# A change to a kernel

A Trainium2 kernel in raw Bass. Each change is traced through the code before it is run; then its result is given, and at the end why.

## The inputs

From the reference program:

~~~python
kernel_name = 'mk_hybrid_d1_jaxref_r4_aa5c6a'
~~~

The reference program's inputs, by name, type and shape:

~~~text
L0_attn_a_x: float32 [4, 1024, 256]
L0_attn_a_M_init: float32 [256, 256]
L0_attn_a_eta_w: float32 [256]
L0_attn_a_eta_b: float32 [1]
L0_attn_a_alpha_w: float32 [256]
L0_attn_a_alpha_b: float32 [1]
L0_attn_a_gate_w: float32 [256]
L0_attn_a_gate_b: float32 [1]
L0_attn_a_vg_w1: float32 [256, 256]
L0_attn_a_vg_w2: float32 [256, 256]
L0_attn_b_Wqkv: float32 [768, 256]
L0_attn_b_bqkv: float32 [768]
L0_attn_b_Wo: float32 [256, 256]
L0_attn_b_bo: float32 [256]
L0_ffn_gate_w: float32 [8, 256]
L0_ffn_w_gate: float32 [8, 256, 352]
L0_ffn_w_up: float32 [8, 256, 352]
L0_ffn_w_down: float32 [8, 352, 256]
L0_ffn_sw_gate: float32 [256, 352]
L0_ffn_sw_up: float32 [256, 352]
L0_ffn_sw_down: float32 [352, 256]
L0_ffn_shared_gate_w: float32 [1, 256]
~~~

## The kernel

This version passes the check below. Parts that the changes do not touch are left out, as marked.

~~~python
import concourse.bass as bass
from concourse import mybir
from contextlib import ExitStack
F32 = mybir.dt.float32
I32 = mybir.dt.int32
U32 = mybir.dt.uint32
BF16 = mybir.dt.bfloat16
ALU = mybir.AluOpType
ACT = mybir.ActivationFunctionType
AX = mybir.AxisListType
P = 128
B, S, D = 4, 1024, 256
# ... lines 13 to 34 left out
def ffn_phase(nc, tag, X, stats, ident, ones, work, W, weights_loaded, xn_d, ys, store=None):
# ... lines 36 to 38 left out
    with ctx:
# ... lines 40 to 95 left out
        ps = [ctx.enter_context(nc.psum_tensor(f"{tag}_ps{i}", [P, 512], F32)) for i in range(8)]
# ... lines 97 to 210 left out
        def _(act):
# ... lines 212 to 238 left out
            def step(n, n0, u, k, i=0):
# ... lines 240 to 242 left out
                before = n0 + u - 1
                if NA <= before and (k == "routed" or before < LAST):
                    j = before - NA
# ... lines 246 to 257 left out
        def _(dve):
# ... lines 259 to 345 left out
            def one_hots(i):
                c = slice(i * PIECE, (i + 1) * PIECE)
# ... lines 348 to 445 left out
        def _(pe):
            def transpose_rows(bank, u):
                for k in range(KD):
                    last = nc.tensor.transpose(bank[:, k * P:(k + 1) * P], src[u][:, k * P:(k + 1) * P], ident[:, :])
# ... lines 450 to 491 left out
            def gate_up(n, u, e):
# ... lines 493 to 497 left out
                for half, (bank, done) in enumerate(((psG, g_done), (psU, u_done))):
                    for k in range(KD):
                        last = nc.tensor.matmul(bank[u][:, 0:I], srcT[u][:, k, :],
# ... lines 501 to 510 left out
            def down(n, u, e, before):
                pe.wait_ge(hidT_ready, n + 1)
                if before == "shared":
                    pe.wait_ge(d_used, n)
                elif before == "routed":
                    pe.wait_ge(y_ready, n - NA)
                elif before == "late":
# ... lines 518 to 562 left out
def memory_phase(nc, tag, X, x_loaded, stats, ident, ones, work, m0T, w1T, w2T, weights_loaded, rates_w, rates_b, gate_w, gate_b, later_loads):
# ... lines 564 to 566 left out
    with ctx:
# ... lines 568 to 604 left out
        ps = [ctx.enter_context(nc.psum_tensor(f"{tag}_ps{i}", [P, 512], F32)) for i in range(8)]
        psO = [ps[0:2], ps[2:4]]; psU = ps[4:6]; psE = ps[6]; psF = ps[7]
# ... lines 607 to 652 left out
        def _(act):
            nc.scalar.preload_act_table(ACT.Sqrt)
            def scales(b):
                tiles = slice(b * TB, (b + 1) * TB)
# ... lines 657 to 690 left out
            def step(tq, v, first=False):
# ... lines 692 to 695 left out
                for o in range(KD):
                    act.wait_ge(o_done, t * KD + (o + 1))
                    nc.scalar.copy(y[q][:, o, :, c, :], psO[c][o][:, 0:B * XC].rearrange("p (b x) -> p b x", b=B)[:, :, 0:CHUNK]
# ... lines 699 to 710 left out
        def _(dve):
# ... lines 712 to 714 left out
            def scales(b):
                tiles = slice(b * TB, (b + 1) * TB)
# ... lines 717 to 816 left out
            def step(tq, v, no_result, first=False):
# ... lines 818 to 821 left out
                for o in range(KD):
                    out = psO[v % 2][o][:, 0:B * XC].rearrange("p (b c) -> p b c", b=B)
# ... lines 824 to 895 left out
        def _(pe):
# ... lines 897 to 941 left out
            def first_memory(t, v, o):
                for k in range(KD):
                    nc.tensor.matmul(psO[v % 2][o][:, 0:B * XC], m0T[:, k, o * P:(o + 1) * P],
# ... lines 945 to 953 left out
                                     start=(k == 0), stop=False, skip_group_check=True)
            def result_outputs(tq, v, i):
                q = 0 if v >= 2 else 1
                b = v % 2 * 2 + i
                pe.wait_ge(y_scaled, tq * 4 + (2 if v >= 2 else 0))
                for o in range(KD):
                    last = nc.tensor.matmul(psF[:, o * P:(o + 1) * P], y[q][:, o, b, :, :].rearrange("p c s -> p (c s)"),
                                            ident[:, :], start=False, stop=(o == KD - 1), skip_group_check=True)
                last.then_inc(f_done, 1)
            def step(tq, v, no_result, first=False, last_step=False):
                t = tq * 4 + v
                q, c = v // 2, v % 2
                if not first:
                    pe.wait_ge(Erow_ready, t)
                for o in range(KD):
                    nc.tensor.matmul(psO[v % 2][o][:, 0:B * XC], Erow[:, o * P:(o + 1) * P],
                                     G[:, t, :, :].rearrange("p b c -> p (b c)"), start=False, stop=True).then_inc(o_done, 1)
                if not last_step:
                    if not first:
                        pe.wait_ge(ye_ready, t)
                    first_memory(t + 1, v + 1, 0)
                pe.wait_ge(y_copied, t * KD + KD)
                if not first:
                    pe.wait_ge(n2_ready, t)
                for j in range(KD):
                    for o in range(KD):
                        last = nc.tensor.matmul(psU[j][:, 0:B * CHUNK], w1T[:, o, j * P:(j + 1) * P],
                                                y[q][:, o, :, c, :], start=(o == 0), stop=(o == KD - 1))
                    last.then_inc(u_done, 1)
                if not last_step:
                    first_memory(t + 1, v + 1, 1)
                if not no_result:
                    result_hidden(tq, v, 0)
                    result_outputs(tq, v, 0)
                pe.wait_ge(hs_ready, t * KD + KD)
                for o in range(KD):
                    for j in range(KD):
                        last = nc.tensor.matmul(psE[:, o * B:(o + 1) * B], w2s[:, j, o * P:(o + 1) * P], hs[:, j, :],
                                                start=(j == 0), stop=(j == KD - 1))
                last.then_inc(e_done, 1)
                if not no_result:
                    result_hidden(tq, v, 1)
                pe.wait_ge(ET_ready, t + 1)
                for o in range(KD):
                    last = nc.tensor.matmul(psE[0:ROWS, D + o * P:D + (o + 1) * P], ET[:, o, :, :].rearrange("p t b -> p (t b)"),
                                            ident[:, :], start=True, stop=True)
                last.then_inc(ER_done, 1)
                pe.wait_ge(prods_ready, t + 1)
                nc.tensor.matmul(psU[1][:, 256:256 + 2 * B], ones[:, :], prods[:, :, :].rearrange("p q b -> p (q b)"),
                                 start=True, stop=True).then_inc(pq_done, 1)
                if not no_result:
                    result_outputs(tq, v, 1)
            for o in range(KD):
                first_memory(0, 0, o)
            for v in range(4):
                step(0, v, v < 2, v == 0)
            with pe.Fori(1, NC // 4 - 1) as tq:
                for v in range(4):
                    step(tq, v, False)
            for v in range(4):
                step(NC // 4 - 1, v, False, False, v == 3)
            for v in range(2):
                for i in range(2):
                    result_hidden(NC // 4, v, i)
                    result_outputs(NC // 4, v, i)
HEADS, HD = 16, 16
GROUP = 4
NG = HEADS // GROUP
CT = 4
CW = CT * P
NCH = TOKENS // CW
QT = S // P
HALF = 512
Q_PARTS = [0, 0, 0, 1, 1, 2]
K_PARTS = [0, 1, 2, 0, 1, 0]
KROWS = len(Q_PARTS) * HD
MROWS = KROWS + 3
VC = HD + 1
UNITS = QT * GROUP
SLOTS = 2 * QT
# ... lines 1034 to 1039 stand in the diff
        self.ks = [sb(f"ks{g}", [MROWS, GROUP, S], BF16) for g in range(NG)]
        self.va = [sb(f"va{g}", [P, QT, GROUP * VC]) for g in range(NG)]
        self.mx = [sb(f"mx{v}", [P, UNITS]) for v in range(2)]
        self.mxr = sb("mxr", [P, QT * GROUP])
        self.zeros = sb("zeros", [P, QT * GROUP])
        self.mx3 = sb("mx3", [P, QT, GROUP, 3], BF16)
        self.mxT = [sb(f"mxT{v}", [GROUP * 3, S], BF16) for v in range(2)]
        self.loaded = [sem(f"loaded{g}") for g in range(NG)]
        self.v_loaded = [sem(f"v_loaded{g}") for g in range(NG)]
        self.unit_done = sem("unit_done")
        self.unit_used = sem("unit_used")
        self.mx_ready = sem("mx_ready")
        self.mxT_done = sem("mxT_done")
        self.mxT_ready = sem("mxT_ready")
        self.mx_rows = [sem(f"mx_rows{g}") for g in range(NG)]
        self.rows_ready = sem("rows_ready")
def following(b, g):
    return (b, g + 1) if g + 1 < NG else (b + 1, 0)
def before(b, g, n):
    return b * (NG * n) + g * n
def load_group(sp, a, b, g, qk_d, v_d):
    for dst, w, parts in ((a.qs, 0, Q_PARTS), (a.ks, 1, K_PARTS)):
        for i, part in enumerate(parts):
            sp.dma_start(dst[g][i * HD:(i + 1) * HD, :, :],
                         qk_d[w, part, b, g * GROUP * HD:(g + 1) * GROUP * HD, :]
                         .rearrange("(r d) t -> d r t", d=HD)).then_inc(a.loaded[g], 16)
    sp.dma_start(a.va[g][:, :, :], v_d[b, g, :, :, :]).then_inc(a.v_loaded[g], 16)
def by_columns(nc, out, stationary, moving):
    for j in range(0, P, 32):
        last = nc.tensor.matmul(out[j:j + 32, :], stationary[:, j:j + 32], moving, start=True, stop=True,
                                tile_position=(0, j), skip_group_check=True)
    return last
def maximum_products(nc, a, bank, g, v):
    q, r = divmod(v, GROUP)
    for h in range(2):
        product = by_columns(nc, bank[:, h, :], a.qs[g][0:KROWS, r, q * P:(q + 1) * P],
                             a.ks[g][0:KROWS, r, h * HALF:(h + 1) * HALF])
    return product
def maximum_reduction(nc, a, bank, g, v):
    return nc.vector.tensor_reduce(a.mx[g % 2][:, v:v + 1], bank[:, :, :].rearrange("p h k -> p (h k)"), AX.X, ALU.max)
def maximum_parts(nc, pool, a, g, found):
    pool.wait_ge(*found)
    mx = a.mx[g % 2]
    part = lambda i: a.mx3[:, :, :, i].rearrange("p q r -> p (q r)")
    nc.gpsimd.tensor_tensor(part(0), mx[:, :], a.zeros[:, :], ALU.add)
    pool.drain()
    nc.gpsimd.tensor_tensor(a.mxr[:, :], mx[:, :], part(0), ALU.subtract)
    pool.drain()
    nc.gpsimd.tensor_copy(part(1), a.mxr[:, :])
    pool.drain()
    nc.gpsimd.tensor_tensor(part(2), a.mxr[:, :], part(1), ALU.subtract).then_inc(a.mx_ready, 1)
def maxima_rows(nc, pe, a, bank, identb, b, g, v, bank_free):
    pe.wait_ge(a.mx_ready, before(b, g, 1) + 1)
    if bank_free is not None:
        pe.wait_ge(*bank_free)
    for q in range(QT // 2):
        last = nc.tensor.matmul(bank[0:GROUP * 3, q * P:(q + 1) * P],
                                a.mx3[:, v * (QT // 2) + q, :, :].rearrange("p r c -> p (r c)"),
                                identb[:, :], start=True, stop=True)
    last.then_inc(a.mxT_done, 1)
def maxima_out(nc, act, a, bank, b, g, v):
    act.wait_ge(a.mxT_done, before(b, g, 2) + (v + 1))
    nc.scalar.copy(a.mxT[g % 2][:, v * HALF:(v + 1) * HALF], bank[0:GROUP * 3, :]).then_inc(a.mxT_ready, 1)
def place_rows(sp, a, b, g):
    sp.wait_ge(a.mxT_ready, before(b, g, 2) + 2)
    for r in range(GROUP):
        sp.dma_start(a.qs[g][KROWS:MROWS, r, :], a.mxT[g % 2][r * 3:(r + 1) * 3, :]).then_inc(a.mx_rows[g], 16)
def attention_phase(nc, tag, X, stats, ident, identb, wqk, wv, bqk, bv, bo, weights_loaded, qk_d, v_d, O):
    ctx = ExitStack()
    sems = []
    ctx.callback(release, nc, sems)
    with ctx:
        sb = lambda n, s, d=F32: ctx.enter_context(nc.sbuf_tensor(f"{tag}_{n}", s, d))
        sem = lambda n: new_semaphore(nc, sems, f"{tag}_{n}")
        a = HandedOn(sb, sem)
        qkv_phase(nc, f"{tag}_qkv", X, stats, ident, identb, wqk, wv, bqk, bv, bo, weights_loaded, a, qk_d, v_d)
        scores_phase(nc, f"{tag}_scores", ident, identb, a, qk_d, v_d, O)
def qkv_phase(nc, tag, X, stats, ident, identb, wqk, wv, bqk, bv, bo, weights_loaded, a, qk_d, v_d):
    ctx = ExitStack()
    sems = []
    ctx.callback(release, nc, sems)
    with ctx:
# ... lines 1122 to 1129 left out
        vt = [[sb(f"vt{u}{j}", [P, HEADS, VC]) for j in range(CT)] for u in range(2)]
        ps = [ctx.enter_context(nc.psum_tensor(f"{tag}_ps{i}", [P, 512], F32)) for i in range(6)]
        psT, psQ, psV = ps[0:2], ps[2:4], ps[4:6]
        psS = ctx.enter_context(nc.psum_tensor(f"{tag}_psS", [P, 2, HALF], F32))
# ... lines 1134 to 1148 left out
        def _(sp):
            for c in range(NCH):
# ... lines 1151 to 1156 left out
                for j in range(CT):
                    sp.wait_ge(v_ready, c * CT + j + 1)
                    sp.dma_start(v_d[b, :, :, half * CT + j, :].rearrange("g p c -> p g c"),
                                 vt[u][j][:, :, :].rearrange("p (g h) c -> p g (h c)", g=NG)).then_inc(v_stored[u], 16)
# ... lines 1161 to 1166 left out
                if 1 <= c < 1 + NG:
# ... lines 1168 to 1172 left out
        def _(pool):
            nc.gpsimd.memset(a.zeros[:, :], 0.0).then_inc(a.rows_ready, 1)
            pool.wait_ge(a.rows_ready, 1)
            for g in range(NG):
# ... lines 1177 to 1222 left out
        def _(dve):
            nc.vector.memset(eps[:, :], EPS)
            for u in range(2):
                for j in range(CT):
                    nc.vector.memset(vt[u][j][:, :, HD:VC], 1.0)
# ... lines 1228 to 1273 left out
                last.then_inc(T_done, 1)
            def maxima(c, i):
                for g, v in early_maxima(c, i):
                    if v == 0:
                        pe.wait_ge(a.loaded[g], 16 * 2 * len(Q_PARTS))
                    if (g, v) != (0, 0):
                        pe.wait_ge(a.unit_used, g * UNITS + v)
                    maximum_products(nc, a, psS, g, v).then_inc(a.unit_done, 1)
            rows_in(0)
            pe.wait_ge(*weights_loaded)
            for c in range(NCH):
                u = c % 2
                pe.wait_ge(xT_ready, c + 1)
                for m in range(NM):
                    if c * NM + m >= 2:
                        pe.wait_ge(rest_ready, c * NM + m - 1)
                    for k in range(KD):
                        last = nc.tensor.matmul(psQ[m % 2][:, :], wqk[:, k, m * P:(m + 1) * P], xT[u][:, k, :],
                                                start=(k == 0), stop=(k == KD - 1))
                    last.then_inc(qk_done, 1)
                    maxima(c, m)
                if c == NCH - 1:
                    for v in range(2):
                        maxima_rows(nc, pe, a, psT[v], identb, 0, 0, v, None)
                if c + 1 < NCH:
                    rows_in(c + 1)
                for j in range(CT):
                    if c * CT + j >= 2:
                        pe.wait_ge(v_ready, c * CT + j - 1)
                    for k in range(KD):
                        last = nc.tensor.matmul(psV[j % 2][:, 0:D], xT[u][:, k, j * P:(j + 1) * P], wv[:, k, :],
                                                start=(k == 0), stop=(k == KD - 1))
                    last.then_inc(v_done, 1)
                    maxima(c, NM + j)
def taken_along(b, g, s):
    nb, ng = following(b, g)
    first = (s + LEAD) % SLOTS * SHARE
    if s >= SLOTS - LEAD:
        nb, ng = following(nb, ng)
    return nb, ng, range(first, first + SHARE) if in_range(nb, ng) else ()
def in_range(b, g):
    return not (isinstance(b, int) and b >= B)
MAX_T = (SLOTS - LEAD, SLOTS - LEAD + 1)
SUMS_T = (2, QT + 2)
def units_before(b, g, s):
    uses = lambda g, s: len(taken_along(b, g, s)[2]) + (s in SUMS_T)
    here = sum(uses(gg, x) for gg in range(g) for x in range(SLOTS)) + sum(uses(g, x) for x in range(s))
    return b * (NG * (UNITS + len(SUMS_T))) + here, here % 2
def exps_of(b, g):
    uses = []
    for s in range(SLOTS):
        uses += [(s, r) for r in range(GROUP)]
        if s in MAX_T and in_range(*following(b, g)):
            uses.append(MAX_T.index(s))
    return uses
def scores_phase(nc, tag, ident, identb, a, qk_d, v_d, O):
    ctx = ExitStack()
    sems = []
    ctx.callback(release, nc, sems)
    with ctx:
        sb = lambda n, s, d=F32: ctx.enter_context(nc.sbuf_tensor(f"{tag}_{n}", s, d))
        sem = lambda n: new_semaphore(nc, sems, f"{tag}_{n}")
        qs, ks, va, loaded, v_loaded = a.qs, a.ks, a.va, a.loaded, a.v_loaded
        mxT_ready, mx_rows = a.mxT_ready, a.mx_rows
        pt = [sb(f"pt{v}", [P, GROUP, HALF]) for v in range(2)]
        osb = [sb(f"osb{h}", [P, HALF]) for h in range(2)]
        rden = [sb(f"rden{h}", [P, QT // 2, GROUP]) for h in range(2)]
        psS = [ctx.enter_context(nc.psum_tensor(f"{tag}_psS{h}", [P, 2, HALF], F32)) for h in range(2)]
        psE = [ctx.enter_context(nc.psum_tensor(f"{tag}_psE{h}", [P, HALF], F32)) for h in range(E_BANKS)]
        psO = ctx.enter_context(nc.psum_tensor(f"{tag}_psO", [P, HALF], F32))
        psO_cleared = sem("psO_cleared")
        s_done = sem("s_done"); s_used = sem("s_used")
        e_done = sem("e_done"); p_ready = sem("p_ready"); pv_done = sem("pv_done")
        o_ready = sem("o_ready")
        EARLY = 4
        exps_before = lambda b, g, s, r: before(b, g, SLOTS * GROUP) + (s * GROUP + r)
        block = ctx.enter_context(nc.Block())
        @block.sync
        def _(sp):
            def group(b, g, last):
# ... lines 1354 to 1360 stand in the diff
                    group(b, g, False)
            for g in range(NG):
                group(B - 1, g, True)
        @block.gpsimd
        def _(pool):
            def parts(b, g):
                maximum_parts(nc, pool, a, following(b, g)[1], (s_used, units_before(b, g, SLOTS - LEAD)[0]))
            with pool.Fori(0, B - 1) as b:
                for g in range(NG):
                    parts(b, g)
            for g in range(NG - 1):
                parts(B - 1, g)
        @block.scalar
        def _(act):
            nc.scalar.preload_act_table(ACT.Exp)
            def exps(b, g, s, r, first=False):
# ... lines 1377 to 1397 stand in the diff
                        maxima_out(nc, act, a, psE[exps_of(b, g).index(v) % E_BANKS], *following(b, g), v)
            slots(0, 0, range(EARLY), first=True)
            with act.Fori(0, B - 1) as b:
                for g in range(NG):
                    slots(b, g, range(EARLY, SLOTS))
                    slots(*following(b, g), range(EARLY))
            for g in range(NG):
                slots(B - 1, g, range(EARLY, SLOTS), last=g == NG - 1)
                if g + 1 < NG:
                    slots(B - 1, g + 1, range(EARLY))
            sums_out(B - 1, NG - 1, 1)
        @block.vector
        def _(dve):
            nc.vector.memset(psO[:, :], 0.0).then_inc(psO_cleared, 1)
            def divide(b, g, h, use, bank):
                dve.wait_ge(s_done, use + 1)
                view = psS[bank][:, 0, :].rearrange("p (t r c) -> p t r c", r=GROUP, c=32)
                nc.vector.reciprocal(rden[h][:, :, :], view[:, :, :, HD])
                dve.drain()
                tiles = bass.ds(b * QT + h * (QT // 2), QT // 2)
                nc.vector.tensor_tensor(O[:, tiles, g * GROUP * HD:(g + 1) * GROUP * HD]
                                        .rearrange("p t (r c) -> p t r c", c=HD), view[:, :, :, 0:HD],
                                        rden[h][:, :, :, None].to_broadcast([P, QT // 2, GROUP, HD]),
                                        ALU.mult).then_inc(s_used, 1)
            def slots(b, g, which, first=False):
                for s in which:
                    use, bank = units_before(b, g, s)
                    nb, ng, which_max = taken_along(b, g, s)
                    for v in which_max:
                        dve.wait_ge(s_done, use + 1)
                        maximum_reduction(nc, a, psS[bank], ng, v).then_inc(s_used, 1)
                        use, bank = use + 1, 1 - bank
                    if s == SUMS_T[0] and not first:
                        divide(*(b, g - 1) if g else (b - 1, NG - 1), 1, use, bank)
                    elif s == SUMS_T[0]:
                        dve.wait_ge(s_done, use + 1)
                        dve.drain().then_inc(s_used, 1)
                    if s == SUMS_T[1]:
                        divide(b, g, 0, use, bank)
            slots(0, 0, range(EARLY), first=True)
            with dve.Fori(0, B - 1) as b:
                for g in range(NG):
                    slots(b, g, range(EARLY, SLOTS))
                    slots(*following(b, g), range(EARLY))
            for g in range(NG):
                slots(B - 1, g, range(EARLY, SLOTS))
                if g + 1 < NG:
                    slots(B - 1, g + 1, range(EARLY))
            use, bank = units_before(B - 1, NG - 1, SLOTS)
            divide(B - 1, NG - 1, 1, use, bank)
        @block.tensor
        def _(pe):
            def bank_of_exps(b, g, use, first=False):
                uses = exps_of(b, g)
                if use < E_BANKS:
                    if not first:
                        pe.wait_ge(p_ready, before(b, g, SLOTS * GROUP) + (use - E_BANKS + 1))
                elif isinstance(uses[use - E_BANKS], tuple):
                    pe.wait_ge(p_ready, exps_before(b, g, *uses[use - E_BANKS]) + 1)
                else:
                    pe.wait_ge(mxT_ready, before(*following(b, g), 2) + (uses[use - E_BANKS] + 1))
                return psE[use % E_BANKS]
            def scores(b, g, s, r, first=False):
                half, kt = divmod(s, QT)
# ... lines 1462 to 1477 stand in the diff
                if not (first and use < 2):
                    pe.wait_ge(s_used, use - 1)
                maximum_products(nc, a, psS[bank], ng, v).then_inc(s_done, 1)
            def sums_T(b, g, h, use, bank):
                pe.wait_ge(o_ready, before(b, g, 2) + (h + 1))
                pe.wait_ge(s_used, use - 1)
                for q in range(QT // 2):
                    last = nc.tensor.transpose(psS[bank][:, 0, q * P:(q + 1) * P], osb[h][:, q * P:(q + 1) * P], ident[:, :])
                last.then_inc(s_done, 1)
            def slots(b, g, which, first=False, last=False):
                nb, ng = following(b, g)
                pb, pg = (b, g - 1) if g else (b - 1, NG - 1)
                for s in which:
                    use, bank = units_before(b, g, s)
                    mb, mg, units = taken_along(b, g, s)
                    if s == 0:
# ... lines 1494 to 1513 stand in the diff
                        pe.wait_ge(s_used, use - 1)
                        pe.drain().then_inc(s_done, 1)
                    if s == SUMS_T[1]:
                        sums_T(b, g, 0, use, bank)
                    if s in MAX_T and not last:
                        v = MAX_T.index(s)
                        maxima_rows(nc, pe, a, bank_of_exps(b, g, exps_of(b, g).index(v)), identb, nb, ng, v, None)
            pe.wait_ge(psO_cleared, 1)
            slots(0, 0, range(EARLY), first=True)
            with pe.Fori(0, B - 1) as b:
                for g in range(NG):
                    slots(b, g, range(EARLY, SLOTS))
                    slots(*following(b, g), range(EARLY))
            for g in range(NG):
# ... lines 1528 to 1534 stand in the diff
    ctx = ExitStack()
    sems = []
    ctx.callback(release, nc, sems)
    with ctx:
        sb = lambda n, s, d=F32: ctx.enter_context(nc.sbuf_tensor(f"{tag}_{n}", s, d))
        sem = lambda n: new_semaphore(nc, sems, f"{tag}_{n}")
        o = [sb(f"o{u}", [P, D]) for u in range(4)]
        oT = [sb(f"oT{u}", [P, KD, P]) for u in range(2)]
        psT = [ctx.enter_context(nc.psum_tensor(f"{tag}_psT{u}", [P, 512], F32)) for u in range(2)]
        psY = [ctx.enter_context(nc.psum_tensor(f"{tag}_psY{u}", [P, 512], F32)) for u in range(2)]
        o_copied = sem("o_copied"); T_done = sem("T_done"); oT_ready = sem("oT_ready"); y_done = sem("y_done"); y_used = sem("y_used")
        block = ctx.enter_context(nc.Block())
        @block.scalar
        def _(act):
            def rows_out(t, u):
                act.wait_ge(T_done, t + 1)
                nc.scalar.copy(oT[u % 2][:, :, :].rearrange("p k t -> p (k t)"), psT[u % 2][:, 0:D]).then_inc(oT_ready, 1)
            for u in range(4):
                nc.scalar.copy(o[u][:, :], O[:, u, :]).then_inc(o_copied, 1)
            with act.Fori(0, NT // 4 - 1) as tt:
                for u in range(4):
                    rows_out(tt * 4 + u, u)
                    nc.scalar.copy(o[u][:, :], O[:, tt * 4 + (u + 4), :]).then_inc(o_copied, 1)
            for u in range(4):
                rows_out(NT - 4 + u, u)
        @block.vector
        def _(dve):
            with dve.Fori(0, NT // 4) as tt:
                for u in range(4):
                    t = tt * 4 + u
                    dve.wait_ge(y_done, t + 1)
                    nc.vector.tensor_tensor(X[:, t, :], X[:, t, :], psY[u % 2][:, 0:D], ALU.add).then_inc(y_used, 1)
                    dve.wait_ge(y_used, t + 1)
                    nc.vector.bn_stats(stats[:, t, :], X[:, t, :])
        @block.tensor
        def _(pe):
            def transposes(t, u, first=False):
                pe.wait_ge(o_copied, t + 1)
                if not first:
                    pe.wait_ge(oT_ready, t - 1)
                for k in range(KD):
                    last = nc.tensor.transpose(psT[u % 2][:, k * P:(k + 1) * P], o[u][:, k * P:(k + 1) * P], ident[:, :])
                last.then_inc(T_done, 1)
            def product(t, u, first=False):
                pe.wait_ge(oT_ready, t + 1)
                if not first:
                    pe.wait_ge(y_used, t - 1)
                for k in range(KD):
                    last = nc.tensor.matmul(psY[u % 2][:, 0:D], oT[u % 2][:, k, :], wo[:, k, :],
                                            start=(k == 0), stop=(k == KD - 1))
                last.then_inc(y_done, 1)
            transposes(0, 0, True)
            pe.wait_ge(*weights_loaded)
            for t in range(3):
                transposes(t + 1, t + 1, t == 0)
                product(t, t, t < 2)
            with pe.Fori(0, NT // 4 - 1) as tt:
                for u in range(4):
                    t = tt * 4 + (3 + u)
                    transposes(t + 1, u)
                    product(t, (3 + u) % 4)
            product(NT - 1, 3)
def memory_moe_attention_moe_kernel(nc, x, m0T, w1T, w2T, rates_w, rates_b, gate_w, gate_b,
                                    gate_up, down_a, down_b, router, wqk, wv, wo, bqk, bv, bo, out):
    ctx = ExitStack()
    with ctx:
        def alloc(where, name, shape, dtype=F32):
            return where.enter_context(nc.sbuf_tensor(name, shape, dtype))
        X = alloc(ctx, "X", [P, NT, D])
        stats = alloc(ctx, "stats", [P, NT, 6])
        ident = alloc(ctx, "ident", [P, P]); identb = alloc(ctx, "identb", [P, P], BF16)
        ones = alloc(ctx, "ones", [P, P])
        work = alloc(ctx, "work", [P, NT, D])
        W = {"router": alloc(ctx, "W_router", [P, KD, E + 1])}
        Wqk = alloc(ctx, "Wqk", [P, KD, 2 * D]); Wv = alloc(ctx, "Wv", [P, KD, D])
        Bqk = alloc(ctx, "Bqk", [P, 2 * KD]); Bv = alloc(ctx, "Bv", [P, D]); Bo = alloc(ctx, "Bo", [P, D])
        xn_d = nc.dram_tensor("normalised_rows", [TOKENS, D], F32).ap()
        ys = nc.dram_tensor("expert_rows", [ROWS_ALL + SLOTS_ALL, D], F32).ap()
        qk_d = nc.dram_tensor("query_key_parts", [2, 3, B, D, S], BF16).ap()
        v_d = nc.dram_tensor("values", [B, NG, P, QT, GROUP * VC], F32).ap()
# ... lines 1615 to 1622 left out
        with first_half:
# ... lines 1624 to 1639 left out
            with nc.Block() as block:
                @block.sync
                def _(sp):
                    for q, loaded in enumerate(x_loaded):
                        tiles = slice(q * NT // len(x_loaded), (q + 1) * NT // len(x_loaded))
# ... lines 1645 to 1723 left out
~~~

## The check

Each version is built for the chip and then run in the instruction-level simulator with its race detector on. The run must end, and the outputs must be finite and agree with the reference within bounds. A version can fail by a data race, a semaphore race, a deadlock, NaN or inf, wrong values, a read of memory that it has not written, or a refusal by the build. The simulator fills memory that was never written with NaN and refuses most reads of bytes that still belong to an earlier tile.

## Change 1, to the kernel above

~~~diff
--- before.py
+++ after.py
@@ -1034,6 +1034,7 @@
 SHARE = UNITS // SLOTS
 LEAD = 4
 E_BANKS = 3
+PV_COLS = HALF // 2
 class HandedOn:
     def __init__(self, sb, sem):
         self.qs = [sb(f"qs{g}", [MROWS, GROUP, S], BF16) for g in range(NG)]
@@ -1354,7 +1355,7 @@
                 if not (last and g == NG - 1):
                     place_rows(sp, a, *following(b, g))
                 if not last:
-                    sp.wait_ge(pv_done, before(b, g, SLOTS) + SLOTS)
+                    sp.wait_ge(pv_done, before(b, g, 2 * SLOTS) + 2 * SLOTS)
                     load_group(sp, a, b + 1, g, qk_d, v_d)
             with sp.Fori(0, B - 1) as b:
                 for g in range(NG):
@@ -1377,21 +1378,19 @@
                 use = exps_of(b, g).index((s, r))
                 act.wait_ge(e_done, exps_before(b, g, s, r) + 1)
                 if not first:
-                    act.wait_ge(pv_done, before(b, g, SLOTS) + (s - 1))
+                    act.wait_ge(pv_done, before(b, g, 2 * SLOTS) + 2 * (s - 1))
                 nc.scalar.activation(pt[s % 2][:, r, :], psE[use % E_BANKS][:, :], ACT.Exp,
                                      scale=HD ** -0.5).then_inc(p_ready, 1)
             def sums_out(b, g, h):
-                act.wait_ge(pv_done, before(b, g, SLOTS) + (h + 1) * QT)
+                act.wait_ge(pv_done, before(b, g, 2 * SLOTS) + 2 * (h + 1) * QT)
                 nc.scalar.copy(osb[h][:, :], psO[:, :]).then_inc(o_ready, 1)
             def slots(b, g, which, first=False, last=False):
                 for s in which:
-                    for r in (0, 1):
-                        exps(b, g, s, r, first and s < 2)
-                    if s == 0 and not first:
+                    if s == 1 and not first:
                         sums_out(*(b, g - 1) if g else (b - 1, NG - 1), 1)
-                    if s == QT:
+                    if s == QT + 1:
                         sums_out(b, g, 0)
-                    for r in (2, 3):
+                    for r in range(GROUP):
                         exps(b, g, s, r, first and s < 2)
                     if s in MAX_T and not last:
                         v = MAX_T.index(s)
@@ -1462,16 +1461,18 @@
                 bank = bank_of_exps(b, g, exps_of(b, g).index((s, r)), first)
                 by_columns(nc, bank[:, :], ks[g][0:MROWS, r, kt * P:(kt + 1) * P],
                            qs[g][0:MROWS, r, half * HALF:(half + 1) * HALF]).then_inc(e_done, 1)
-            def sums(b, g, s, first=False):
+            def sums(b, g, s, part, first=False):
                 half, kt = divmod(s, QT)
-                pe.wait_ge(p_ready, exps_before(b, g, s, GROUP))
-                if s == 0:
-                    pe.wait_ge(v_loaded[g], b * 16 + 16)
-                if kt == 0 and not first:
+                if part == 0:
+                    pe.wait_ge(p_ready, exps_before(b, g, s, GROUP))
+                    if s == 0:
+                        pe.wait_ge(v_loaded[g], b * 16 + 16)
+                if kt == 0 and part == 0 and not first:
                     pe.wait_ge(o_ready, before(b, g, 2) + half)
+                cols = slice(part * PV_COLS, (part + 1) * PV_COLS)
                 for r in range(GROUP):
-                    last = nc.tensor.matmul(psO[32 * r:32 * r + VC, :], va[g][:, kt, r * VC:(r + 1) * VC],
-                                            pt[s % 2][:, r, :], start=(kt == 0), stop=(kt == QT - 1),
+                    last = nc.tensor.matmul(psO[32 * r:32 * r + VC, cols], va[g][:, kt, r * VC:(r + 1) * VC],
+                                            pt[s % 2][:, r, cols], start=(kt == 0 and part == 0), stop=(kt == QT - 1 and part == 1),
                                             tile_position=(0, 32 * r), skip_group_check=True)
                 last.then_inc(pv_done, 1)
             def unit(b, g, s, ng, v, use, bank, first=False):
@@ -1494,20 +1495,18 @@
                         pe.wait_ge(mx_rows[g], b * (16 * GROUP) + 16 * GROUP)
                     if s == SLOTS - LEAD and units:
                         pe.wait_ge(loaded[mg], mb * (16 * 12) + 16 * 12)
-                    for v in units[0:1]:
-                        unit(b, g, s, mg, v, use, bank, first)
-                        use, bank = use + 1, 1 - bank
-                    for r in (0, 1):
-                        scores(b, g, s, r, first and s == 0)
-                    for v in units[1:2]:
-                        unit(b, g, s, mg, v, use, bank, first)
-                        use, bank = use + 1, 1 - bank
-                    if s >= 1:
-                        sums(b, g, s - 1, first and s == 1)
-                    elif not first:
-                        sums(pb, pg, SLOTS - 1)
-                    for r in (2, 3):
-                        scores(b, g, s, r, first and s == 0)
+                    def earlier_sums(part):
+                        if s >= 1:
+                            sums(b, g, s - 1, part, first and s == 1)
+                        elif not first:
+                            sums(pb, pg, SLOTS - 1, part)
+                    for part in range(2):
+                        scores(b, g, s, 2 * part, first and s == 0)
+                        for v in units[part:part + 1]:
+                            unit(b, g, s, mg, v, use, bank, first)
+                            use, bank = use + 1, 1 - bank
+                        scores(b, g, s, 2 * part + 1, first and s == 0)
+                        earlier_sums(part)
                     if s == SUMS_T[0] and not first:
                         sums_T(pb, pg, 1, use, bank)
                     elif s == SUMS_T[0]:
@@ -1528,7 +1527,8 @@
                 slots(B - 1, g, range(EARLY, SLOTS), last=g == NG - 1)
                 if g + 1 < NG:
                     slots(B - 1, g + 1, range(EARLY))
-            sums(B - 1, NG - 1, SLOTS - 1)
+            for part in range(2):
+                sums(B - 1, NG - 1, SLOTS - 1, part)
             use, bank = units_before(B - 1, NG - 1, SLOTS)
             sums_T(B - 1, NG - 1, 1, use, bank)
 def out_projection_phase(nc, tag, X, stats, ident, wo, weights_loaded, O):
~~~

### Trace

1. Hunks in order.
   - New constant `PV_COLS = HALF // 2` = 256.
   - SP: the `pv_done` wait before `load_group` doubles its counts.
   - ACT: the `pv_done` waits in `exps` and `sums_out` double. `sums_out` moves from mid slot 0 / slot 8 to the start of slot 1 / slot 9.
   - PE `sums`: gains `part`, covers 256 columns of `psO` and `pt`, and sets start/stop on one part each.
   - PE `slots`: score, unit, score, sums half, twice per slot. Units move behind the first score of each pair.
   - PE tail: the last sums run for both parts.

2. Constants. S=1024 gives QT=8, UNITS=32, SLOTS=16, SHARE=2, EARLY=4, E_BANKS=3. Each part issues four matmuls and `last.then_inc(pv_done, 1)`, so `pv_done` rises by 2 per slot and 32 per group. `before(b, g, 2 * SLOTS)` = 128b+32g matches. The printed waiters on `pv_done` are SP, `exps` and `sums_out`, and all three are doubled. Only PE increments it, and matmuls complete in program order.

3. Does the half-bank start flag harm the sums? At kt=0, part 0 for r writes `psO[32r:32r+17, 0:256]` with start=True. The Trainium skill's PSUM page says this clears the written-bits of the whole 2 KiB bank on that 32-partition quadrant and leaves the data. Part 1 then writes columns 256:512 with start=False, finds clear bits and overwrites. Order at kt=0 is part 0 for r=0..3, then part 1 for r=0..3, so each quadrant is cleared before its part 1. No start=True reaches `psO` between them: the intervening `scores` write `psE` and `unit` writes `psS`. From kt=1 to 7 both halves add. At s=8 (kt=0, half=1) part 0 clears again. The sums are right.

4. Is the missing stop on part 0 a fault? Part 0 never has stop=True. Part 1 of kt=7 does. The same page gives the stop flag no effect on hardware, and `skip_group_check=True` is given. `result_outputs` likewise puts stop only on the last column block of `psF`, so a refusal at build is not indicated. The never-written partitions 32r+17..32r+31 are filled by `nc.vector.memset(psO[:, :], 0.0)`, and PE waits `psO_cleared` before anything.

5. `pt` reuse. `exps(b,g,s)` overwrites `pt[s % 2]`, read by sums of s-2. It waits 32·group + 2(s-1), meaning both parts of slots 0..s-2. For s=5 that is 8: slots 0..3, two each. For s=0 it is base-2: the previous group's slots 0..14, and slot 14 is the one that used `pt[0]`. For s=1 it is the base: previous slot 15 complete, both parts. For first and s<2 nothing was read. Each part 1 read is counted, so no write overtakes it.

6. `psO` against the ACT copy. `sums_out(prev, 1)` waits base_prev + 2·2·8 = base_prev + 32, both parts of slot 15. PE's next writer, sums of slot 0 part 0, waits `o_ready` ≥ 8b+2g, which is that copy. Part 1 has no wait, but stands behind part 0 in PE order. `sums_out(b,g,0)` waits +16, slots 0..7. The next writer, slot 8 part 0, waits `before(b, g, 2) + 1`. PE and ACT therefore never hold the bank together. For (0,0) slot 0 no copy precedes, and the `first` argument skips the wait.

7. Does the later `sums_out` deadlock? Steady slot 0 on PE: score 0, score 1, previous sums part 0, score 2, score 3, part 1. With uses = 66 per group (64 exps + 2 maxima, divisible by 3), score 0 needs previous (15,1), score 1 needs (15,2), score 2 needs (15,3), and score 3 needs `p_ready` of (0,0). ACT runs exps (0,0..3) before `sums_out`, and (0,0) needs only previous slot 14. So PE reaches part 1 and the copy runs at ACT slot 1. PE slot 1: score 0 (use 4) waits for use 1, score 1 (use 5) waits for use 2, and sums of slot 0 wait for exp (0,3) and the copy. ACT has all of these without any later PE work. No cycle.

8. Slot 9 likewise. ACT finishes slot 8's exps, then waits `pv_done` 16, whose last increment is sums(7) part 1, issued in PE slot 8 after score (8,3). In PE slot 9, scores 0 and 1 wait on exps of slot 8, then sums(8) part 0 waits on the copy. It closes. `sums_T` comes at slots 2 and 10, one slot after each copy, waiting `o_ready` base+2 of the previous group and base+1. `osb` reuse: the next write of `osb[0]` waits for a `pv_done` increment issued a group after the `sums_T` read on PE, so it is ordered.

9. Middle and maxima slots. At s=12, `maxima_rows` is use 52 and waits use 49 = (12,1). ACT does `maxima_out` after exps of slot 12. At s=13, scores 0..3 are uses 53..56: 53 waits (12,2), 54 waits (12,3), 55 waits maxima 0 through `mxT_ready`, and 56 waits (13,0). ACT exp (13,0) needs `pv_done` +24, slots 0..11, whose part 1 was issued at the end of PE slot 12's score/sum loop. `maxima_rows` follows that, waiting on Pool's `mx_ready`, which depends on `s_used` up to slot 12. DVE's earlier reductions wait only for units already issued. No cycle.

10. Unit order. `units[part:part + 1]` gives the first unit in part 0 and the second in part 1. `use, bank` advance once per unit as before, and the sequence unit, unit, then `sums_T` still matches DVE's loop. `unit` waits `use - 1`, guarding the bank two uses back. With empty `units`, `()[0:1]` is empty. `use` is reassigned in `slots` itself, and of the variables of `slots` `earlier_sums` reads only `s`, `b`, `g`, `pb`, `pg`, `first`, so closure scope is sound. The waits on `mx_rows` and `loaded` still precede every score and unit in the slot.

11. `e_done` order: `scores(2 * part)` then `2 * part + 1` yields r=0,1,2,3, matching `exps_before(...) + 1`. ACT's `for r in range(GROUP)` keeps that order.

12. Reloads. SP waits base+32 before overwriting `qs[g]`, `ks[g]`, `va[g]`. That last increment comes from sums(15) part 1 in the next group's slot 0, after every score and sum of (b,g). The v load is awaited in part 0 of s=0, ahead of part 1. SP can then reload for b+1, and the slot 12 wait on `loaded[mg]` concerns a group freed at least one group earlier: at g=2 it is `loaded[0]`, released after slot 0 of g=1.

13. Ends. (0,0) slot 0: `earlier_sums` does nothing. Slot 1: both parts pass `first` True. The final group has 64 uses and no maxima. After slot 15 the tail issues both parts, bringing `pv_done` to 4·128 = 512. ACT's last `sums_out` waits 480+32 = 512, and `sums_T` waits 30+2 = 32 on `o_ready`; ACT makes 2·16 = 32 copies.

14. Operands. Output [17, 256] fp32 lies in one bank and starts at partition 32r with tile position (0, 32r). Moving `pt[:, r, cols]` is [128, 256] and stationary is [128, 17]. All row tiles are 0, so the different-row-tile collision does not arise. Memory does not grow: PSUM is 4 + 3 + 1 = 8 banks, unchanged.

15. Weighing. No fault was found. The riskiest access is part 1 at kt=0 writing `psO[..., 256:512]` with start=False. It is closed by `start=(kt == 0 and part == 0)` clearing the whole bank × quadrant first, and by part 0's `o_ready` wait standing ahead of it on PE. The remaining doubt is how the simulator treats a group split over columns. The forecast is a pass.

Verdict before the run: it passes the check (chance of passing: 90 in 100).

### Result

The version passed the check. It also gave the right result on a Trainium2 chip.

## Why change 1 passed

A near version produced NaN or inf:

~~~text
NonfiniteError: att_scores_rden0 has 768 nonfinite elements, 2.34375%
~~~

From that version to this one:

~~~diff
--- before.py
+++ after.py
@@ -1473,5 +1473,5 @@
                 for r in range(GROUP):
                     last = nc.tensor.matmul(psO[32 * r:32 * r + VC, cols], va[g][:, kt, r * VC:(r + 1) * VC],
-                                            pt[s % 2][:, r, cols], start=(kt == 0), stop=(kt == QT - 1),
+                                            pt[s % 2][:, r, cols], start=(kt == 0 and part == 0), stop=(kt == QT - 1 and part == 1),
                                             tile_position=(0, 32 * r), skip_group_check=True)
                 last.then_inc(pv_done, 1)
~~~

The split could most easily have broken in the first key tile. At `kt == 0`, part 0 writes columns 0:256 of the `psO` bank and part 1 writes 256:512, on the same partitions for each `r`. The Trainium skill's PSUM page gives the deciding rule: a starting matmul clears the written-bits of the whole 2 KiB bank on the quadrants it writes and leaves the data. Because of `start=(kt == 0 and part == 0)`, only part 0 clears. Part 1 finds clear bits and overwrites, and kt 1 to 7 add in both halves.

In the near version, part 1 also started. That cleared the bits of columns 0:256 after part 0 had filled them, so part 0 at kt=1 overwrote the kt=0 sum. The first 128 keys vanished from numerator and denominator there. `rden` is the reciprocal of the denominator in column `HD`. The likely route to the message is a query whose weight lies in those keys while its other exponentials underflow, which gives 1/0. The message names only `att_scores_rden0`, not the matmuls. Its 2.34375% implies 32768 elements, sixteen times the 2048 of one `rden[0]`, the size of the `[P, QT // 2, GROUP, HD]` broadcast in which `divide` reads it.

The two versions also differ in `stop`, but the same page gives that flag no effect on hardware.

The trace in hindsight. Step 3 decided the case: it found that part 0 clears the bank × quadrant, that part 1 overwrites, and that no other start reaches `psO` between them. The recounted values hold: 32 increments per group, 512 in all, 66 exp-bank uses and 32 copies. Step 15 doubted "how the simulator treats a group split over columns", and step 4 doubted the missing stop on part 0. The simulator pass settles both for the checker, and the separate correct chip run covers the chip. No step rests on a left-out line.

To carry over. When an accumulation is split by columns within one PSUM bank and quadrant and the column ranges are open at once, check that no matmul issued there after the first carries the start flag; here the other column range relies on the bits that the first one cleared.
